# A change to a kernel

A Trainium2 kernel in raw Bass for eight cores. Each change is traced through the code before it is run; then its result is given, and at the end why.

## The inputs

From the reference program:

~~~python
kernel_name = 'mk_cond_resid_d4_seqx_r8_21c12e'
~~~

The reference program's inputs, by name, type and shape, before any split over the cores:

~~~text
x: float32 [8, 128, 512]
itok_B_3_7: int32 [8]
itok_B_1_14: int32 [8]
itok_Bx16_0_63: int32 [8, 16]
itok_B_207_1644: int32 [8]
itok_B_0_23: int32 [8]
L0_cond_weight: float32 [8, 512, 512]
L1_cond_weight: float32 [16, 512, 512]
L2_cond_Wq: float32 [4096, 512]
L2_cond_Wk: float32 [1024, 512]
L2_cond_Wv: float32 [1024, 512]
L2_cond_Wo: float32 [512, 4096]
L2_cond_q_norm_w: float32 [128]
L2_cond_k_norm_w: float32 [128]
L2_cond_k_cache: float32 [64, 32, 8, 128]
L2_cond_v_cache: float32 [64, 32, 8, 128]
L3_cond_W: float32 [512, 512]
L3_cond_b: float32 [512]
L3_cond_lora_As: float32 [32, 512, 16]
L3_cond_lora_Bs: float32 [32, 16, 512]
~~~

## The kernel

This version passes the check below. Parts that the changes do not touch are left out, as marked.

~~~python
from contextlib import ExitStack
import numpy as np
import concourse.bass as bass
from concourse import mybir
F32 = mybir.dt.float32
F32R = mybir.dt.float32r
BF16 = mybir.dt.bfloat16
I32 = mybir.dt.int32
ALU = mybir.AluOpType
ACT = mybir.ActivationFunctionType
P = 128
NCORES = 8
S, C = 128, 512
KC = C // P
NL3 = 32
N, G, D = 8, 4, 128
H2 = D // 2
PAGES, PSIZE, NPP = 64, 32, 16
L = NPP * PSIZE
LC = L // P
NCH = LC + 1
KEYS = NCH * P
SCORES_AT = (P, P + KEYS)
PER_GATHER = 2
NGATHER = N // PER_GATHER
THETA, EPS = 10000.0, 1e-6
LORA_SCALING = 2.0
RANK = 16
UP_HL, UP_LH = 32, 64
STACK = UP_LH + RANK
MASKED = 1e30
PAGES_AT = 4
NIDS = PAGES_AT + LC + 1
PIECE = 1024
SLOTS = 7
TURNED_FIRST = (1, N - 1)
WARM_UP = 16
FIRST_SPLIT_KV = 3
EARLY = 2
MAGIC = 1.5 * 2.0**23
PI_1, PI_2 = 6.28125, float(np.float32(2 * np.pi - 6.28125))
PI_3 = float(2 * np.pi - 6.28125 - np.float32(2 * np.pi - 6.28125))
PI_DOWN = float(np.nextafter(np.float32(np.pi), np.float32(0)))
def piece_order():
    def q(g):
        return [("q", g, 0), ("q", g, 1)] if g < N else []
    def kv(g):
        return [("kv", g, 0)] if g < N else []
    def o(g):
        return [("o", g, 0), ("o", g, 1)] if 0 <= g < N else []
    order = kv(0) + q(0) + q(1)
    for n in range(N + 1):
        order += kv(n + 1) + q(n + 2) + o(n - 1)
    return order + [("w3", 0, 0), ("w3", 0, 1)]
ORDER = piece_order()
PIECE_AT = {p: i for i, p in enumerate(ORDER)}
def build(nc, x_t, ids, w0, w1, pieces, kv, norm_w, inv_freq, b3, lora_a, lora_b, out):
    with ExitStack() as ctx:
        def sb(name, shape, dt=F32):
            return ctx.enter_context(nc.sbuf_tensor(name, shape, dt))
        def sem(name):
            return ctx.enter_context(nc.semaphore(name))
# ... lines 63 to 88 left out
        mask = sb("mask", [P, KEYS], BF16)
        rope = sb("rope", [P, 4, D])
        ident = sb("ident", [P, P])
        junk = sb("junk", [P, G + 1, D], BF16)
        ids_sb = sb("ids_sb", [P, 3, NIDS], I32)
        scaled, rows_at = sb("scaled", [P, NIDS], I32), sb("rows_at", [P, NIDS], I32)
        tok_f, len_f, pos_f = sb("tok_f", [P, 1]), sb("len_f", [P, 1]), sb("pos_f", [P, 1])
        nw = qsin[:, 0:2, :]
        ifreq, angle, turns, part, quarter, wrap, sine, cosine = (tables[:, t, :] for t in range(8))
        powers = sb("powers", [P, 2, G])
        qss, kss = sb("qss", [P, 2, G]), sb("kss", [P, 2])
        eps = sb("eps", [P, G])
        one, exp_of_one = sb("one", [P, 1]), sb("exp_of_one", [P, 1])
        qss_e, kss_e = sb("qss_e", [P, G]), sb("kss_e", [P, 1])
        rq, rk = sb("rq", [P, 2, G]), sb("rk", [P, 2])
        shift, rows = sb("shift", [P, 2, G]), sb("rows", [P, 2, G])
        rrows, last_rrows = sb("rrows", [P, G]), sb("last_rrows", [P, G])
        flat = probs[:, :, :, :].rearrange("p a h k -> p (a h k)")
        w0_sb, w1_sb = flat[:, 0:KC * C], flat[:, KC * C:2 * KC * C]
        ps_s = ctx.enter_context(nc.psum_tensor("ps_s", [P, 3 * 512], F32))
        ps_a = [ctx.enter_context(nc.psum_tensor(f"ps_a{n}", [P, 512], F32)) for n in range(2)]
        ps_t = [ctx.enter_context(nc.psum_tensor(f"ps_t{n}", [P, 512], F32)) for n in range(2)]
        ps_o = ctx.enter_context(nc.psum_tensor("ps_o", [P, 512], F32))
        knew_t = ps_a[1][:, 2 * D:3 * D]
        x2_nat = ps_t[0][:, :]
        l0_chunk = [ps_s[:, 0:S], ps_s[:, C:C + S], ps_s[:, 2 * C:2 * C + S], ps_a[0][:, 0:S]]
        l1_chunk = [ps_t[0][:, 0:S], ps_t[1][:, 0:S], ps_o[:, 0:S], ps_s[:, 0:S]]
        down_bank = ps_s[0:STACK, C:C + S]
        y2_bank = [ps_o[:, 0:C // 2], ps_a[1][:, 0:C // 2]]
        x3_bank = [ps_t[0][:, 0:C // 2], ps_t[1][:, 0:C // 2]]
        y3_bank = [ps_a[0][:, 0:C // 2], ps_s[:, 0:C // 2]]
        ld_x, ld_ids, ld_norm, ld_freq, ld_b3 = (sem(n) for n in ("ld_x", "ld_ids", "ld_norm", "ld_freq", "ld_b3"))
        ld_w0, ld_w1, ld_a, ld_b = [sem("ld_w0_0"), sem("ld_w0_1")], [sem("ld_w1_0"), sem("ld_w1_1")], sem("ld_a"), sem("ld_b")
        w01_started, cache_started = sem("w01_started"), sem("cache_started")
        ld_ring = [sem(f"ld_ring{n}") for n in range(SLOTS)]
        ld_kv = [sem(f"ld_kv{n}") for n in range(NGATHER)]
        st_out = sem("st_out")
        const_set, id_made, key_made, ids_scaled, ids_made = (
            sem(n) for n in ("const_set", "id_made", "key_made", "ids_scaled", "ids_made"))
        tab, trig, sines, rope_made, mask_made = (sem(n) for n in ("tab", "trig", "sines", "rope_made", "mask_made"))
        l0_done, x1_made, l1_done, x2_made, x2_hi, x2_lo, x2_turned, x2_kept = (
# ... lines 130 to 133 left out
        kct_done, pt_done, qt_done, knt_done, pv_done = (
            sem(n) for n in ("kct_done", "pt_done", "qt_done", "knt_done", "pv_done"))
        s_read, q_sin, q_rot, k_sin, k_rot, y_added = (
            sem(n) for n in ("s_read", "q_sin", "q_rot", "k_sin", "k_rot", "y_added"))
        kct_hi, pt_hi, qt_hi, knt_hi, ot_hi, vn_hi = (
            sem(n) for n in ("kct_hi", "pt_hi", "qt_hi", "knt_hi", "ot_hi", "vn_hi"))
        kct_lo, pt_lo, qt_lo, knt_lo, ot_lo, vn_lo = (
            sem(n) for n in ("kct_lo", "pt_lo", "qt_lo", "knt_lo", "ot_lo", "vn_lo"))
        q_sq, k_sq, exp_done, last_rr, last_normed = (sem(n) for n in ("q_sq", "k_sq", "exp_done", "last_rr", "last_normed"))
        rq_e, rq_made, rk_e, rk_made, rr_made, normed, v_hi, v_lo = (
            sem(n) for n in ("rq_e", "rq_made", "rk_e", "rk_made", "rr_made", "normed", "v_hi", "v_lo"))
        x3_turned, x3_hi, x3_kept, x3_lo, bias_added, y3_done, fin_done = (
            sem(n) for n in ("x3_turned", "x3_hi", "x3_kept", "x3_lo", "bias_added", "y3_done", "fin_done"))
        w3_hi, w3_lo = sem("w3_hi"), [sem("w3_lo_0"), sem("w3_lo_1")]
        a_cleared, a_made, b_hi, b_lo, down_done, down_hi, down_lo = (
            sem(n) for n in ("a_cleared", "a_made", "b_hi", "b_lo", "down_done", "down_hi", "down_lo"))
        block = ctx.enter_context(nc.Block())
        def split_matmul(out_ap, left, right, start, stop):
            (lh, ll), (rh, rl) = left, right
            nc.tensor.matmul(out_ap, lh, rh, start=start, stop=False)
            nc.tensor.matmul(out_ap, lh, rl, start=False, stop=False)
            return nc.tensor.matmul(out_ap, ll, rh, start=False, stop=stop)
        def steps(step):
            for n in range(-1, N + 1):
                step(n, lambda m, n=n: 0 <= n + m < N)
        def piece(kind, g, h=0):
            return ring[:, PIECE_AT[kind, g, h] % SLOTS, :]
        def piece_in(eng, kind, g, h=0):
            i = PIECE_AT[kind, g, h]
            eng.wait_ge(ld_ring[i % SLOTS], 16 * (i // SLOTS + 1))
        def cached(g, which):
            lo = (g % PER_GATHER * 2 + which) * D
            return cache[:, g // PER_GATHER, :, lo:lo + D]
        def cache_in(eng, g):
            eng.wait_ge(ld_kv[g // PER_GATHER], 16 * LC)
        def wo_split(g, h):
            return (woh[:, h, :], wol[:, h, :]) if g < N - 2 else (wqh[:, g % 2, h, :], wql[:, g % 2, h, :])
        def heads_split(g):
            return (oth[:, :], otl[:, :]) if g < N - 2 else (qth[:, (g + 1) % 2, :], qtl[:, (g + 1) % 2, :])
        def q_parts(g):
            return 2 if g < EARLY else 1
        def q_count(g, part=None):
            return sum(q_parts(i) for i in range(g)) + (q_parts(g) if part is None else part + 1)
        def q_heads(g, part):
            n = G // q_parts(g)
            return slice(part * n * D, (part + 1) * n * D)
        def heads_of(g, part):
            n = G // q_parts(g)
            return slice(part * n, (part + 1) * n)
        def q_bank(g, part):
            return (ps_t[1] if g < EARLY and part == 0 else ps_a[0])[:, q_heads(g, part)]
        def by_head(bank):
            return bank.rearrange("p (h d) -> p h d", d=D)
        def qt_bank(g, part):
            return (ps_t[1] if part else ps_o)[:, q_heads(g, part)]
        def pt_bank(g, c):
            return ps_s[:, (c - 2) * C:(c - 1) * C] if g == N - 1 and c >= 2 else ps_t[(c + 1) % 2][:, :]
        def cols(k):
            return slice(k * S, (k + 1) * S)
        def half(h):
            return slice(h * C // 2, (h + 1) * C // 2)
        @block.sync
        def _(sp):
            def load(i):
                kind, g, h = ORDER[i]
                if i >= SLOTS:
                    was, wg, wh = ORDER[i - SLOTS]
                    if was == "kv":
                        sp.wait_ge(kv_done, wg + 1) if wg < FIRST_SPLIT_KV else sp.wait_ge(wkv_lo, wg + 1 - FIRST_SPLIT_KV)
                    else:
                        sp.wait_ge((wq_lo if was == "q" else wo_lo)[wh], wg + 1)
                sp.dma_start(ring[:, i % SLOTS, :], pieces[i, :, :]).then_inc(ld_ring[i % SLOTS], 16)
            sp.dma_start(ids_sb[:, :, :], ids).then_inc(ld_ids, 16)
# ... lines 207 to 221 left out
            sp.wait_ge(st_out, 32)
        @block.gpsimd
        def _(pool):
            def low(out_ap, in_ap, hi_ap, s):
                return pool.tensor_tensor(out_ap, in_ap, hi_ap.bitcast(F32), ALU.subtract).then_inc(s, 1)
            def gather(out_ap, table, col, s, n=P, started=None):
                pool.indirect_dma_start(out_ap, None, table, bass.IndirectOffsetOnAxis(rows_at[0:n, col:col + 1], 0),
                                        engine_sem=started).then_inc(s, 16)
            pool.memset(ident[:, :], 0.0).then_inc(const_set, 1)
            pool.memset(powers[:, 0, :], -0.5).then_inc(const_set, 1)
            pool.memset(powers[:, 1, :], -1.0).then_inc(const_set, 1)
            pool.memset(eps[:, :], D * EPS).then_inc(const_set, 1)
            pool.memset(one[:, :], 1.0).then_inc(const_set, 1)
            pool.iota(tok_f[:, :], [[0, 1]], base=0, channel_multiplier=1,
                      allow_small_or_imprecise_dtypes=True).then_inc(key_made, 1)
            pool.iota(key_f[:, :], [[1, L]], base=0, channel_multiplier=0,
                      allow_small_or_imprecise_dtypes=True).then_inc(key_made, 1)
            pool.wait_ge(const_set, 5)
            pool.affine_select(out=ident[:, :], in_=ident[:, :], compare_op=ALU.not_equal, fill=1.0, base=0,
                               pattern=[[-1, P]], channel_multiplier=1).then_inc(id_made, 1)
            pool.wait_ge(ids_made, 1)
            for h in range(2):
                gather(w0_sb[:, h * PIECE:(h + 1) * PIECE], w0[h], 0, ld_w0[h])
            for h in range(2):
                gather(w1_sb[:, h * PIECE:(h + 1) * PIECE], w1[h], 1, ld_w1[h], started=w01_started if h else None)
            def gather_cache(n, c):
                gather(cache[:, n, c, :], kv[n], PAGES_AT + c, ld_kv[n], started=cache_started if (n, c) == (0, LC - 1) else None)
            chunks = [(n, c) for n in range(NGATHER) for c in range(LC)]
            def gather_caches(count):
                for _ in range(count):
                    gather_cache(*chunks.pop(0))
            gather_caches(2 * LC + 1)
            def wq_low(g, h):
                pool.wait_ge(wq_hi, 2 * g + h + 1)
                if 0 < g < 4:
                    pool.wait_ge(wq_lo[h], g)
                low(wql[:, g % 2, h, :], piece("q", g, h), wqh[:, g % 2, h, :], wq_lo[h])
            def wo_low(g, h):
                pool.wait_ge(wo_hi, 2 * g + h + 1)
                hi, lo = wo_split(g, h)
                low(lo, piece("o", g, h), hi, wo_lo[h])
            def step(n, has):
                par, nxt = n % 2, (n + 1) % 2
                def query_norm(g, part=0):
                    at, count, buf = heads_of(g, part), q_count(g, part), g % 2
                    pool.wait_ge(q_sq, count)
                    if g > 1:
                        pool.wait_ge(s_read, 2 * (g - 1))
                    if g > 0:
                        pool.wait_ge(rq_made, q_count(g - 1))
                    pool.tensor_tensor(qss_e[:, at], qss[:, buf, at], eps[:, at], ALU.add).then_inc(rq_e, 1)
                    pool.wait_ge(rq_e, count)
                    pool.tensor_tensor(rq[:, buf, at], qss_e[:, at], powers[:, 0, at], ALU.pow).then_inc(rq_made, 1)
                def key_norm():
                    pool.wait_ge(k_sq, n + 2)
                    if has(0):
                        pool.wait_ge(rk_made, n + 1)
                        pool.wait_ge(k_rot, n + 1)
                    pool.tensor_tensor(kss_e[:, :], kss[:, nxt:nxt + 1], eps[:, 0:1], ALU.add).then_inc(rk_e, 1)
                    pool.wait_ge(rk_e, n + 2)
                    pool.tensor_tensor(rk[:, nxt:nxt + 1], kss_e[:, :], powers[:, 0, 0:1], ALU.pow).then_inc(rk_made, 1)
                def normalise(pair):
                    cut = slice(2 * pair, 2 * pair + 2)
                    pool.wait_ge(exp_done, G * n + 2 * pair + 2)
                    if n > 0 or pair:
                        pool.wait_ge(normed, 2 * n + pair)
                    pool.tensor_tensor(rrows[:, cut], rows[:, par, cut], powers[:, 1, cut], ALU.pow).then_inc(rr_made, 1)
                    pool.wait_ge(rr_made, 2 * n + pair + 1)
                    pool.tensor_tensor(probs[:, par, cut, :], probs[:, par, cut, :],
                                       rrows[:, cut].unsqueeze(2).to_broadcast([P, 2, KEYS]), ALU.mult).then_inc(normed, 1)
                def values_low():
                    pool.wait_ge(v_hi, n + 1)
                    low(vl[:, par, 0:LC, :], cached(n, 1), vh[:, par, 0:LC, :], v_lo)
                if n == -1:
                    key_norm()
                    gather_caches(LC)
                    query_norm(0, 0)
                    wq_low(1, 0)
                elif n == 0:
                    key_norm()
                    query_norm(0, 1)
                    normalise(0)
                    wq_low(2, 1)
                    query_norm(1, 0)
                    normalise(1)
                    query_norm(1, 1)
                    values_low()
                    gather_caches(1)
                elif n == 1:
                    values_low()
                    key_norm()
                    normalise(0)
                    wq_low(3, 0)
                    query_norm(2)
                    normalise(1)
                elif n < N:
                    wo_low(n - 2, 1)
                    values_low()
                    normalise(0)
                    if has(1):
                        key_norm()
                        query_norm(n + 1)
                        normalise(1)
                    if has(2):
                        wq_low(n + 2, 1)
                    if n in (2, 3):
                        gather_caches(1)
                    if n == N - 2:
                        gather(a_sb[:, :], lora_a, 2, ld_a)
                        pool.wait_ge(rope_made, 1)
                        gather(b_sb, lora_b, 3, ld_b, STACK)
                    if n == N - 1:
                        wo_low(N - 2, 1)
                        pool.wait_ge(qt_done, q_count(N - 1))
                        pool.memset(a_stack, 0.0).then_inc(a_cleared, 1)
                        pool.wait_ge(a_cleared, 1)
                        pool.wait_ge(ld_a, 16)
                        for at in (0, UP_HL, UP_LH):
                            pool.tensor_copy(a_stack[:, :, at:at + RANK],
                                             a_sb[:, :].rearrange("p (k r) -> p k r", r=RANK)).then_inc(a_made, 1)
                        wo_low(N - 1, 1)
# ... lines 343 to 346 left out
            pool.wait_ge(b_hi, 1)
            hl = slice(UP_HL, UP_HL + RANK)
            low(b_split[hl, :], b_sb[hl, :], b_split[hl, :], b_lo)
            pool.wait_ge(b_lo, 1)
            pool.wait_ge(ld_b3, 16)
            for h in range(2):
                pool.wait_ge(y_added, N - 1 + h)
                pool.tensor_tensor(biased[:, half(h)], acc[:, half(h)], b3_sb[:, half(h)], ALU.add).then_inc(bias_added, 1)
        @block.scalar
        def _(act):
            def high(out_ap, in_ap, s):
                return nc.scalar.activation(out_ap, in_ap, ACT.Copy).then_inc(s, 1)
            def wq_high(g, h):
                piece_in(act, "q", g, h)
                if g > 1:
                    act.wait_ge(q_done, q_count(g - 2))
                high(wqh[:, g % 2, h, :], piece("q", g, h), wq_hi)
            def wkv_high(g):
                piece_in(act, "kv", g)
                if g > FIRST_SPLIT_KV:
                    act.wait_ge(kv_done, g)
                high(kvh[:, :], piece("kv", g), wkv_hi)
            def wo_high(g, h):
                piece_in(act, "o", g, h)
                if g >= N - 2:
                    act.wait_ge(q_done, q_count(g))
                elif g > 0:
                    act.wait_ge(wo_done, g)
                high(wo_split(g, h)[0], piece("o", g, h), wo_hi)
            def w3_high(h):
                piece_in(act, "w3", 0, h)
                act.wait_ge(wo_done, N - 2)
                high(w3h[:, h, :], piece("w3", 0, h), w3_hi)
            act.wait_ge(trig, 1)
            nc.scalar.activation(sine, angle, ACT.Sin).then_inc(sines, 1)
            nc.scalar.activation(cosine, quarter, ACT.Sin).then_inc(sines, 1)
            act.wait_ge(const_set, 5)
            nc.scalar.activation(exp_of_one[:, :], one[:, :], ACT.Exp)
            for h in range(2):
                wq_high(0, h)
            for h in range(2):
                act.wait_ge(x2_made, KC // 2 * (h + 1))
                high(x2th[:, half(h)], x2t[:, half(h)], x2_hi)
            def step(n, has):
                par, nxt = n % 2, (n + 1) % 2
                def keys_high(g):
                    act.wait_ge(kct_done, g + 1)
                    if g > 1:
                        act.wait_ge(s_done, 2 * (g - 1))
                    high(kth[:, g % 2, 0:L], ps_t[0][:, :], kct_hi)
                def values_high():
                    cache_in(act, n)
                    if has(-2):
                        act.wait_ge(pv_done, n - 1)
                    high(vh[:, par, 0:LC, :], cached(n, 1), v_hi)
                def exp(h):
                    act.wait_ge(s_read, 2 * n + h // 2 + 1)
                    row = probs[:, par, h, :]
                    nc.scalar.activation(row, row, ACT.Exp, bias=shift[:, par, h:h + 1], scale=-1.0,
                                         accum_out=rows[:, par, h:h + 1]).then_inc(exp_done, 1)
                def query_squares(part):
                    act.wait_ge(q_sin, q_count(n + 1, part))
                    if has(0):
                        act.wait_ge(rq_made, q_count(n))
                    at = heads_of(n + 1, part)
                    for i, h in enumerate(range(at.start, at.stop)):
                        last = nc.scalar.activation(junk[:, h, :], q_bank(n + 1, part)[:, i * D:(i + 1) * D], ACT.Square,
                                                    accum_out=qss[:, nxt, h:h + 1])
                    last.then_inc(q_sq, 1)
                def key_squares():
                    act.wait_ge(kv_done, n + 2)
                    if has(0):
                        act.wait_ge(rk_made, n + 1)
                    nc.scalar.activation(junk[:, G, :], ps_a[1][:, 0:D], ACT.Square,
                                         accum_out=kss[:, nxt:nxt + 1]).then_inc(k_sq, 1)
                def probs_high(c):
                    act.wait_ge(pt_done, NCH * (n - 1) + c + 1)
                    high(pth[:, c % 3, :], pt_bank(n - 1, c), pt_hi)
                def queries_high(g, part=0):
                    act.wait_ge(qt_done, q_count(g, part))
                    high(qth[:, g % 2, q_heads(g, part)], qt_bank(g, part), qt_hi)
                def new_key_high():
                    act.wait_ge(knt_done, n + 2)
                    high(kth[:, nxt, L:KEYS], knew_t, knt_hi)
                def new_value_high():
                    act.wait_ge(knt_lo, n + 2)
                    high(vh[:, nxt, LC, :], ps_a[1][:, D:2 * D], vn_hi)
                if n == -1:
                    key_squares()
# ... lines 436 to 462 left out
                else:
# ... lines 464 to 476 left out
                    if has(0):
                        if has(-2):
                            act.wait_ge(normed, 2 * (n - 1))
                        for h in range(2):
                            exp(h)
# ... lines 482 to 538 left out
        def _(dve):
            def low(out_ap, in_ap, hi_ap, s):
                return nc.vector.tensor_tensor(out_ap, in_ap, hi_ap.bitcast(F32), ALU.subtract).then_inc(s, 1)
            dve.wait_ge(ld_ids, 16)
            nc.vector.tensor_tensor(scaled[:, :], ids_sb[:, 0, :], ids_sb[:, 1, :], ALU.mult).then_inc(ids_scaled, 1)
            dve.wait_ge(ids_scaled, 1)
            nc.vector.tensor_tensor(rows_at[:, :], scaled[:, :], ids_sb[:, 2, :], ALU.add).then_inc(ids_made, 1)
            count = [0]
            def link(ins):
                count[0] += 1
                ins.then_inc(tab, 1)
                dve.wait_ge(tab, count[0])
# ... lines 551 to 567 left out
            def wq_low(g, h):
                dve.wait_ge(wq_hi, 2 * g + h + 1)
                if 0 < g < 4:
                    dve.wait_ge(wq_lo[h], g)
                low(wql[:, g % 2, h, :], piece("q", g, h), wqh[:, g % 2, h, :], wq_lo[h])
            def wo_low(g, h):
                dve.wait_ge(wo_hi, 2 * g + h + 1)
                hi, lo = wo_split(g, h)
                low(lo, piece("o", g, h), hi, wo_lo[h])
# ... lines 577 to 579 left out
            def turn_table(out_ap, trig_ap, norm_ap, negated):
                if negated:
                    return nc.vector.scalar_tensor_tensor(out_ap, trig_ap, -1.0, norm_ap, ALU.mult, ALU.mult)
                return nc.vector.tensor_tensor(out_ap, trig_ap, norm_ap, ALU.mult)
# ... lines 584 to 591 left out
            for k in range(KC):
                dve.wait_ge(l0_done, k + 1)
                nc.vector.tensor_tensor(x1t[:, cols(k)], l0_chunk[k], x0t[:, cols(k)], ALU.add).then_inc(x1_made, 1)
            wq_low(0, 0)
            for k in range(KC):
                dve.wait_ge(l1_done, k + 1)
                nc.vector.tensor_tensor(x2t[:, cols(k)], l1_chunk[k], x1t[:, cols(k)], ALU.add).then_inc(x2_made, 1)
            for h in range(2):
                dve.wait_ge(x2_hi, h + 1)
                low(x2tl[:, half(h)], x2t[:, half(h)], x2th[:, half(h)], x2_lo)
            wq_low(0, 1)
            dve.wait_ge(mask_made, 1)
            dve.wait_ge(rope_made, 1)
            def step(n, has):
                par, nxt = n % 2, (n + 1) % 2
                def shifts(pair):
                    dve.wait_ge(rq_made, q_count(n, pair % q_parts(n)))
                    dve.wait_ge(s_done, 2 * n + pair + 1)
                    for h in (2 * pair, 2 * pair + 1):
                        at_s = SCORES_AT[h % 2]
                        last = nc.vector.tensor_tensor_reduce(
                            probs[:, par, h, :], ps_s[:, at_s:at_s + KEYS], mask[:, :], rq[:, par, h:h + 1], 3.0e38,
                            ALU.add, ALU.min, shift[:, par, h:h + 1])
                    last.then_inc(s_read, 1)
                def probs_low(c):
                    dve.wait_ge(pt_hi, NCH * (n - 1) + c + 1)
                    low(ptl[:, c % 3, :], pt_bank(n - 1, c), pth[:, c % 3, :], pt_lo)
                def table(which, lo, width, at):
                    return rope[:, which, lo:lo + width].unsqueeze(1).to_broadcast([P, at.stop - at.start, width])
                def keys_low():
                    dve.wait_ge(kct_hi, n + 2)
                    low(ktl[:, nxt, 0:L], ps_t[0][:, :], kth[:, nxt, 0:L], kct_lo)
                def query_rotation(part=0):
                    g, at = n + 1, heads_of(n + 1, part)
                    dve.wait_ge(q_done, q_count(g, part))
                    if has(0):
                        dve.wait_ge(qt_done, q_count(n))
                    q, rot, turned = by_head(q_bank(g, part)), qrot[:, at, :], qsin[:, at, :]
                    nc.vector.tensor_tensor(rot, q, table(0, 0, D, at), ALU.mult)
                    nc.vector.tensor_tensor(turned[:, :, 0:H2], q[:, :, H2:D], table(1, 0, H2, at), ALU.mult)
                    nc.vector.tensor_tensor(turned[:, :, H2:D], q[:, :, 0:H2], table(1, H2, H2, at), ALU.mult).then_inc(q_sin, 1)
                    dve.wait_ge(q_sin, q_count(g, part))
                    nc.vector.tensor_tensor(rot, rot, turned, ALU.add).then_inc(q_rot, 1)
                def key_rotation():
                    dve.wait_ge(rk_made, n + 2)
                    if has(0):
                        dve.wait_ge(knt_done, n + 1)
                    k, f = ps_a[1], rk[:, nxt:nxt + 1]
                    nc.vector.scalar_tensor_tensor(krot[:, :], k[:, 0:D], f, rope[:, 2, :], ALU.mult, ALU.mult)
                    nc.vector.scalar_tensor_tensor(ksin[:, 0:H2], k[:, H2:D], f, rope[:, 3, 0:H2], ALU.mult, ALU.mult)
                    nc.vector.scalar_tensor_tensor(ksin[:, H2:D], k[:, 0:H2], f, rope[:, 3, H2:D], ALU.mult, ALU.mult)\
                        .then_inc(k_sin, 1)
                    dve.wait_ge(k_sin, n + 2)
                    nc.vector.tensor_tensor(krot[:, :], krot[:, :], ksin[:, :], ALU.add).then_inc(k_rot, 1)
                def queries_low(g, part=0):
                    dve.wait_ge(qt_hi, q_count(g, part))
                    at = q_heads(g, part)
                    low(qtl[:, g % 2, at], qt_bank(g, part), qth[:, g % 2, at], qt_lo)
                def new_key_low():
                    dve.wait_ge(knt_hi, n + 2)
                    low(ktl[:, nxt, L:KEYS], knew_t, kth[:, nxt, L:KEYS], knt_lo)
                def new_value_low():
                    dve.wait_ge(vn_hi, n + 2)
                    low(vl[:, nxt, LC, :], ps_a[1][:, D:2 * D], vh[:, nxt, LC, :], vn_lo)
                def last_normalise(h):
                    dve.wait_ge(exp_done, G * n + h + 1)
                    nc.vector.reciprocal(last_rrows[:, h:h + 1], rows[:, par, h:h + 1]).then_inc(last_rr, 1)
                    dve.wait_ge(last_rr, h - 1)
                    nc.vector.tensor_scalar(probs[:, par, h, :], probs[:, par, h, :], last_rrows[:, h:h + 1], None, ALU.mult)\
                        .then_inc(last_normed, 1)
                def result_add(g):
                    dve.wait_ge(wo_done, g + 1)
                    dve.wait_ge(y_added, g) if g > 0 else dve.wait_ge(x2_kept, 1)
                    nc.vector.tensor_tensor(acc[:, :], ps_o[:, :], acc[:, :], ALU.add).then_inc(y_added, 1)
                if n == -1:
                    key_rotation()
                    query_rotation(0)
                    keys_low()
                    queries_low(0)
                    new_key_low()
                    query_rotation(1)
                    new_value_low()
                elif n == 0:
                    shifts(0)
                    queries_low(0, 1)
                    wq_low(1, 1)
                    key_rotation()
                    shifts(1)
                    query_rotation(0)
                    keys_low()
                    queries_low(1)
                    new_key_low()
                    query_rotation(1)
                    wq_low(2, 0)
                    new_value_low()
                else:
                    if has(0):
                        if has(-2):
                            dve.wait_ge(pt_done, NCH * (n - 1))
                        shifts(0)
                    if n == 1:
                        queries_low(1, 1)
                    if has(1):
                        keys_low()
                        if n + 1 >= FIRST_SPLIT_KV:
                            dve.wait_ge(wkv_hi, n + 2 - FIRST_SPLIT_KV)
                            low(kvl[:, :], piece("kv", n + 1), kvh[:, :], wkv_lo)
                        query_rotation()
                    if n in TURNED_FIRST:
                        for c in range(2):
                            probs_low(c)
                    if has(0):
                        shifts(1)
                    if n == N - 1:
                        for c in (2, 3):
                            probs_low(c)
                        last_normalise(2)
# ... lines 709 to 716 left out
                        probs_low(2)
                    if n == N:
                        result_add(N - 3)
                        probs_low(2)
                    if has(2) and n > 1:
                        wq_low(n + 2, 0)
                    if has(1):
                        if n > 1:
                            result_add(n - 2)
                            probs_low(2)
                        key_rotation()
                    if n != N - 1:
                        for c in range(3, NCH):
                            probs_low(c)
                    if n == N:
                        wo_low(N - 1, 0)
                    if has(1):
                        queries_low(n + 1)
                        new_key_low()
                        wo_low(n - 1, 0)
                    dve.wait_ge(ot_hi, n)
                    hi, lo = heads_split(n - 1)
                    low(lo, ps_a[0][:, :], hi, ot_lo)
                    if has(1):
                        new_value_low()
# ... lines 742 to 745 left out
            for h in range(2):
                dve.wait_ge(wo_done, N - 1 + h)
                nc.vector.tensor_tensor(acc[:, half(h)], y2_bank[h], acc[:, half(h)], ALU.add).then_inc(y_added, 1)
            for h in range(2):
                dve.wait_ge(x3_hi, h + 1)
                dve.wait_ge(x3_kept, h + 1)
                low(x3tl[:, half(h)], x3t[:, half(h)], x3th[:, half(h)], x3_lo)
            dve.wait_ge(down_hi, 1)
            lh = slice(UP_LH, UP_LH + RANK)
            nc.vector.scalar_tensor_tensor(down[lh, :], down_bank[lh, :], LORA_SCALING, down[lh, :].bitcast(F32),
                                           ALU.mult, ALU.subtract).then_inc(down_lo, 1)
            for h in range(2):
                dve.wait_ge(bias_added, h + 1)
                dve.wait_ge(y3_done, h + 1)
                nc.vector.tensor_tensor(fin[:, half(h)], y3_bank[h], biased[:, half(h)], ALU.add).then_inc(fin_done, 1)
        @block.tensor
        def _(pe):
            def layer(chunk, w, loads, xt, made, done):
                for k in range(KC):
                    if made is not None:
                        pe.wait_ge(made, k + 1)
                    if k % 2 == 0:
                        pe.wait_ge(loads[k // 2], 16)
                    for o in range(KC):
                        last = nc.tensor.matmul(chunk[o], w[:, k * C + o * P:k * C + (o + 1) * P], xt[:, cols(k)],
                                                start=k == 0, stop=k == KC - 1)
                        if k == KC - 1:
                            last.then_inc(done, 1)
# ... lines 774 to 779 left out
            def head_out(g, h, bank, columns):
                if h % 2 == 0:
                    pe.wait_ge(wo_lo[h // 2], g + 1)
                hi, lo = wo_split(g, h // 2)
                w = slice(h % 2 * C + columns.start, h % 2 * C + columns.stop)
                head = [part[:, h * S:(h + 1) * S] for part in heads_split(g)]
                return split_matmul(bank, head, (hi[:, w], lo[:, w]), h == 0 and g < N - 1, h == G - 1 and g != N - 2)
            def x3_turn(h):
                pe.wait_ge(y_added, N - 1 + h)
                for k in range(2):
                    last = nc.tensor.transpose(x3_bank[h][:, cols(k)], acc[:, cols(2 * h + k)], ident[:, :])
                last.then_inc(x3_turned, 1)
            def last_heads(g, b, heads=range(G)):
                pe.wait_ge(ot_lo, g + 1)
                if g == N - 2:
                    pe.wait_ge(vn_lo, N) if b else pe.wait_ge(y_added, N - 2)
                for h in heads:
                    if (g, b, h) == (N - 1, 1, G // 2):
                        x3_turn(0)
                    last = head_out(g, h, y2_bank[b], half(b))
                if g == N - 1:
                    last.then_inc(wo_done, 1)
            def step(n, has):
                par, nxt, prev = n % 2, (n + 1) % 2, (n - 1) % 2
                def scores(pair):
                    pe.wait_ge(qt_lo, q_count(n, pair % q_parts(n)))
                    for h in (2 * pair, 2 * pair + 1):
                        q = (qth[:, par, h * S:(h + 1) * S], qtl[:, par, h * S:(h + 1) * S])
                        at_s = SCORES_AT[h % 2]
                        edge = 512 * (at_s // 512 + 1) - at_s
                        for lo, hi in ((0, edge), (edge, KEYS)):
                            if h == 0 and hi == KEYS:
                                pe.wait_ge(knt_lo, n + 1)
                            last = split_matmul(ps_s[:, at_s + lo:at_s + hi], q,
                                                (kth[:, par, lo:hi], ktl[:, par, lo:hi]), True, True)
                    last.then_inc(s_done, 1)
                def cached_keys(g):
                    cache_in(pe, g)
                    if g > 2:
                        pe.wait_ge(pt_lo, NCH * (g - 2))
                    elif g == 2:
                        pe.wait_ge(kct_lo, g)
                    elif g == 1:
                        pe.wait_ge(x2_kept, 1)
                    for c in range(LC):
                        last = nc.tensor.transpose(ps_t[0][:, c * P:(c + 1) * P], cached(g, 0)[:, c, :], ident[:, :])
                    last.then_inc(kct_done, 1)
                def queries():
                    if has(-2):
                        pe.wait_ge(ot_lo, n - 1)
                    elif has(0):
                        pe.wait_ge(q_rot, q_count(n))
                        pe.wait_ge(q_sq, q_count(n))
                    for part in range(q_parts(n + 1)):
                        at = q_heads(n + 1, part)
                        if n == 0 and part == 0:
                            pe.wait_ge(qt_lo, q_count(0))
                        for k in range(KC):
                            if k % 2 == 0:
# ... lines 839 to 847 left out
                def queries_turn(g, part=0):
                    pe.wait_ge(q_rot, q_count(g, part))
                    if g > EARLY:
                        pe.wait_ge(y_added, g - 2)
                    elif g > 0:
                        pe.wait_ge(qt_lo, q_count(g - 1))
                    if part:
                        pe.wait_ge(q_sq, q_count(g, 0))
                    at = heads_of(g, part)
                    bank = qt_bank(g, part)
# ... lines 858 to 860 left out
                def new_key_turn():
                    pe.wait_ge(k_rot, n + 2)
                    nc.tensor.transpose(knew_t, krot[:, :], ident[:, :]).then_inc(knt_done, 1)
                def new_keys():
# ... lines 865 to 881 left out
                def probs_turn(c):
                    if c >= 2:
                        pe.wait_ge(s_read, 2 * N) if n == N else chunk_read(c - 2)
                    for h in range(G):
                        last = nc.tensor.transpose(pt_bank(n - 1, c)[:, h * S:(h + 1) * S],
                                                   probs[:, prev, h, c * P:(c + 1) * P], ident[:, :])
                    last.then_inc(pt_done, 1)
                def chunk_read(c):
                    pe.wait_ge(pt_lo, NCH * (n - 1) + c + 1)
                def values(c):
                    chunk_read(c)
                    last = split_matmul(ps_a[0][:, :], (vh[:, prev, c, :], vl[:, prev, c, :]),
                                        (pth[:, c % 3, :], ptl[:, c % 3, :]), c == 0, c == NCH - 1)
                    if c == NCH - 1:
                        last.then_inc(pv_done, 1)
                def project(heads):
                    pe.wait_ge(ot_lo, n - 1)
                    if not has(1):
                        pe.wait_ge(y_added, n - 2)
                    for h in heads:
                        last = head_out(n - 2, h, ps_o[:, :], slice(0, C))
                    if heads[-1] == G - 1:
                        last.then_inc(wo_done, 1)
                def first_turns():
                    pe.wait_ge(normed, 2 * n if has(0) else 2 * n - 1)
                    if not has(0):
                        pe.wait_ge(last_normed, 2)
                    if has(-2):
                        pe.wait_ge(pt_lo, NCH * (n - 1))
                    else:
                        pe.wait_ge(qt_lo, q_count(n))
                    probs_turn(0)
                    if has(1):
                        pe.wait_ge(kct_lo, n + 2)
                    probs_turn(1)
# ... lines 917 to 925 left out
                elif n == 0:
# ... lines 927 to 930 left out
                    new_keys()
                    pe.wait_ge(s_read, 1)
                    scores(1)
                    queries()
# ... lines 935 to 937 left out
                else:
                    if has(0):
                        pe.wait_ge(kct_lo, n + 1)
                        pe.wait_ge(s_read, 2 * n)
                        scores(0)
                    if n == 1:
# ... lines 944 to 952 left out
                    if has(0):
                        pe.wait_ge(s_read, 2 * n + 1)
                        scores(1)
                    if n not in TURNED_FIRST:
# ... lines 957 to 966 left out
                    if has(1):
                        pe.wait_ge(q_rot, q_count(n + 1))
                        pe.wait_ge(q_sq, q_count(n + 1))
                    else:
                        pe.wait_ge(ot_lo, n - 1)
# ... lines 972 to 993 left out
            def base(h, b, x, w):
                for k in (2 * h, 2 * h + 1):
                    at = k % 2 * C
                    nc.tensor.matmul(y3_bank[b], x[:, cols(k)], w[:, h, at + half(b).start:at + half(b).stop],
                                     start=k == 0 and x is x3th and w is w3h, stop=False)
            def lora_down(h):
                pe.wait_ge(x3_kept, h + 1)
                for k in (2 * h, 2 * h + 1):
                    last = nc.tensor.matmul(down_bank, a_stack[:, k, :], x3t[:, cols(k)], start=k == 0, stop=k == KC - 1)
                if h == 1:
                    last.then_inc(down_done, 1)
            def lora_up(b):
                pe.wait_ge(b_lo, 1)
                pe.wait_ge(down_lo, 1)
                nc.tensor.matmul(y3_bank[b], down[:, :], b_split[:, half(b)], start=False, stop=True).then_inc(y3_done, 1)
# ... lines 1009 to 1034 left out
def kernel(x, itok_B_3_7, itok_B_1_14, itok_Bx16_0_63, itok_B_207_1644, itok_B_0_23, L0_cond_weight, L1_cond_weight,
# ... lines 1036 to 1039 left out
    def flip(w):
        w = np.asarray(w)
        lead, o, k = w.shape[:-2], w.shape[-2], w.shape[-1] // P
        w = w.reshape(*lead, o, k, P)
        return np.moveaxis(w, (-1, -2, -3), (-3, -2, -1)).reshape(*lead, P, k * o)
    def halves(w):
        return w.reshape(*w.shape[:-1], 2, PIECE)
# ... lines 1047 to 1058 left out
    rows_per_id = np.tile(np.array([P, P, P, RANK] + [PSIZE] * LC + [0], np.int32), (P, 1))
# ... lines 1060 to 1072 left out
    def own(b):
        page_cols = np.repeat(pages[b].reshape(LC, P // PSIZE), PSIZE, axis=1).T
        ids = [np.repeat(i[b:b + 1], P)[:, None] for i in (id0, id1, id3, id3)]
        ids = np.concatenate(ids + [page_cols, np.repeat(lens[b:b + 1], P)[:, None]], axis=1)
        return {"x_t": flip(np.asarray(x)[b]), "ids": np.stack([ids, rows_per_id, row_in_id], axis=1)}
    sent = [{f"in_{name}": np.ascontiguousarray(a) for name, a in {**own(b), **same}.items()} for b in range(NCORES)]
    nc = bacc.Bacc("TRN2", target_bir_lowering=False, num_devices=1)
    t = {name: nc.dram_tensor(name, a.shape, mybir.dt.from_np(a.dtype), kind="ExternalInput").ap() for name, a in sent[0].items()}
    out = nc.dram_tensor("out", (S, C), F32, kind="ExternalOutput").ap()
# ... lines 1082 to 1089 left out
~~~

## The check

Each version is built for the chip and then run in the instruction-level simulator with its race detector on. The run must end, and the outputs must be finite and agree with the reference within bounds. A version can fail by a data race, a semaphore race, a deadlock, NaN or inf, wrong values, a read of memory that it has not written, or a refusal by the build. The simulator fills memory that was never written with NaN and refuses most reads of bytes that still belong to an earlier tile.

## Change 1, to the kernel above

~~~diff
--- before.py
+++ after.py
@@ -37,6 +37,7 @@
 WARM_UP = 16
 FIRST_SPLIT_KV = 3
 EARLY = 2
+SINGLE_NORMS = 3
 MAGIC = 1.5 * 2.0**23
 PI_1, PI_2 = 6.28125, float(np.float32(2 * np.pi - 6.28125))
 PI_3 = float(2 * np.pi - 6.28125 - np.float32(2 * np.pi - 6.28125))
@@ -95,13 +96,12 @@
         tok_f, len_f, pos_f = sb("tok_f", [P, 1]), sb("len_f", [P, 1]), sb("pos_f", [P, 1])
         nw = qsin[:, 0:2, :]
         ifreq, angle, turns, part, quarter, wrap, sine, cosine = (tables[:, t, :] for t in range(8))
-        powers = sb("powers", [P, 2, G])
-        qss, kss = sb("qss", [P, 2, G]), sb("kss", [P, 2])
-        eps = sb("eps", [P, G])
+        power = sb("power", [P, G + 1])
+        squares, squares_e, norms = (sb(n, [P, 2, G + 1]) for n in ("squares", "squares_e", "norms"))
+        qss, rq = squares[:, :, 0:G], norms[:, :, 0:G]
+        eps = sb("eps", [P, G + 1])
         one, exp_of_one = sb("one", [P, 1]), sb("exp_of_one", [P, 1])
-        qss_e, kss_e = sb("qss_e", [P, G]), sb("kss_e", [P, 1])
-        rq, rk = sb("rq", [P, 2, G]), sb("rk", [P, 2])
-        shift, rows = sb("shift", [P, 2, G]), sb("rows", [P, 2, G])
+        shift = sb("shift", [P, 2, G])
         rrows, last_rrows = sb("rrows", [P, G]), sb("last_rrows", [P, G])
         flat = probs[:, :, :, :].rearrange("p a h k -> p (a h k)")
         w0_sb, w1_sb = flat[:, 0:KC * C], flat[:, KC * C:2 * KC * C]
@@ -110,6 +110,7 @@
         ps_t = [ctx.enter_context(nc.psum_tensor(f"ps_t{n}", [P, 512], F32)) for n in range(2)]
         ps_o = ctx.enter_context(nc.psum_tensor("ps_o", [P, 512], F32))
         knew_t = ps_a[1][:, 2 * D:3 * D]
+        rows = ps_a[1][:, 3 * D:3 * D + 2 * G].rearrange("p (a h) -> p a h", h=G)
         x2_nat = ps_t[0][:, :]
         l0_chunk = [ps_s[:, 0:S], ps_s[:, C:C + S], ps_s[:, 2 * C:2 * C + S], ps_a[0][:, 0:S]]
         l1_chunk = [ps_t[0][:, 0:S], ps_t[1][:, 0:S], ps_o[:, 0:S], ps_s[:, 0:S]]
@@ -147,6 +148,8 @@
         w3_hi, w3_lo = sem("w3_hi"), [sem("w3_lo_0"), sem("w3_lo_1")]
         a_cleared, a_made, b_hi, b_lo, down_done, down_hi, down_lo = (
             sem(n) for n in ("a_cleared", "a_made", "b_hi", "b_lo", "down_done", "down_hi", "down_lo"))
+        def key_norm_in(eng, g):
+            eng.wait_ge(rk_made, g + 1) if g < SINGLE_NORMS else eng.wait_ge(rq_made, q_count(g))
         block = ctx.enter_context(nc.Block())
         def split_matmul(out_ap, left, right, start, stop):
             (lh, ll), (rh, rl) = left, right
@@ -228,15 +231,14 @@
                 pool.indirect_dma_start(out_ap, None, table, bass.IndirectOffsetOnAxis(rows_at[0:n, col:col + 1], 0),
                                         engine_sem=started).then_inc(s, 16)
             pool.memset(ident[:, :], 0.0).then_inc(const_set, 1)
-            pool.memset(powers[:, 0, :], -0.5).then_inc(const_set, 1)
-            pool.memset(powers[:, 1, :], -1.0).then_inc(const_set, 1)
+            pool.memset(power[:, :], -0.5).then_inc(const_set, 1)
             pool.memset(eps[:, :], D * EPS).then_inc(const_set, 1)
             pool.memset(one[:, :], 1.0).then_inc(const_set, 1)
             pool.iota(tok_f[:, :], [[0, 1]], base=0, channel_multiplier=1,
                       allow_small_or_imprecise_dtypes=True).then_inc(key_made, 1)
             pool.iota(key_f[:, :], [[1, L]], base=0, channel_multiplier=0,
                       allow_small_or_imprecise_dtypes=True).then_inc(key_made, 1)
-            pool.wait_ge(const_set, 5)
+            pool.wait_ge(const_set, 4)
             pool.affine_select(out=ident[:, :], in_=ident[:, :], compare_op=ALU.not_equal, fill=1.0, base=0,
                                pattern=[[-1, P]], channel_multiplier=1).then_inc(id_made, 1)
             pool.wait_ge(ids_made, 1)
@@ -269,23 +271,29 @@
                         pool.wait_ge(s_read, 2 * (g - 1))
                     if g > 0:
                         pool.wait_ge(rq_made, q_count(g - 1))
-                    pool.tensor_tensor(qss_e[:, at], qss[:, buf, at], eps[:, at], ALU.add).then_inc(rq_e, 1)
+                    pool.tensor_tensor(squares_e[:, buf, at], qss[:, buf, at], eps[:, at], ALU.add).then_inc(rq_e, 1)
                     pool.wait_ge(rq_e, count)
-                    pool.tensor_tensor(rq[:, buf, at], qss_e[:, at], powers[:, 0, at], ALU.pow).then_inc(rq_made, 1)
+                    pool.tensor_tensor(rq[:, buf, at], squares_e[:, buf, at], power[:, at], ALU.pow).then_inc(rq_made, 1)
                 def key_norm():
                     pool.wait_ge(k_sq, n + 2)
                     if has(0):
                         pool.wait_ge(rk_made, n + 1)
                         pool.wait_ge(k_rot, n + 1)
-                    pool.tensor_tensor(kss_e[:, :], kss[:, nxt:nxt + 1], eps[:, 0:1], ALU.add).then_inc(rk_e, 1)
+                    pool.tensor_tensor(squares_e[:, nxt, G:], squares[:, nxt, G:], eps[:, G:], ALU.add).then_inc(rk_e, 1)
                     pool.wait_ge(rk_e, n + 2)
-                    pool.tensor_tensor(rk[:, nxt:nxt + 1], kss_e[:, :], powers[:, 0, 0:1], ALU.pow).then_inc(rk_made, 1)
+                    pool.tensor_tensor(norms[:, nxt, G:], squares_e[:, nxt, G:], power[:, G:], ALU.pow).then_inc(rk_made, 1)
+                def both_norms():
+                    g = n + 1
+                    pool.wait_ge(q_sq, q_count(g))
+                    pool.wait_ge(k_sq, g + 1)
+                    pool.wait_ge(s_read, 2 * (g - 1))
+                    pool.wait_ge(k_rot, g - 1)
+                    pool.wait_ge(rq_made, q_count(g - 1))
+                    pool.tensor_tensor(squares_e[:, nxt, :], squares[:, nxt, :], eps[:, :], ALU.add).then_inc(rq_e, 1)
+                    pool.wait_ge(rq_e, q_count(g))
+                    pool.tensor_tensor(norms[:, nxt, :], squares_e[:, nxt, :], power[:, :], ALU.pow).then_inc(rq_made, 1)
                 def normalise(pair):
                     cut = slice(2 * pair, 2 * pair + 2)
-                    pool.wait_ge(exp_done, G * n + 2 * pair + 2)
-                    if n > 0 or pair:
-                        pool.wait_ge(normed, 2 * n + pair)
-                    pool.tensor_tensor(rrows[:, cut], rows[:, par, cut], powers[:, 1, cut], ALU.pow).then_inc(rr_made, 1)
                     pool.wait_ge(rr_made, 2 * n + pair + 1)
                     pool.tensor_tensor(probs[:, par, cut, :], probs[:, par, cut, :],
                                        rrows[:, cut].unsqueeze(2).to_broadcast([P, 2, KEYS]), ALU.mult).then_inc(normed, 1)
@@ -319,8 +327,7 @@
                     values_low()
                     normalise(0)
                     if has(1):
-                        key_norm()
-                        query_norm(n + 1)
+                        both_norms()
                         normalise(1)
                     if has(2):
                         wq_low(n + 2, 1)
@@ -380,7 +387,7 @@
             act.wait_ge(trig, 1)
             nc.scalar.activation(sine, angle, ACT.Sin).then_inc(sines, 1)
             nc.scalar.activation(cosine, quarter, ACT.Sin).then_inc(sines, 1)
-            act.wait_ge(const_set, 5)
+            act.wait_ge(const_set, 4)
             nc.scalar.activation(exp_of_one[:, :], one[:, :], ACT.Exp)
             for h in range(2):
                 wq_high(0, h)
@@ -416,9 +423,9 @@
                 def key_squares():
                     act.wait_ge(kv_done, n + 2)
                     if has(0):
-                        act.wait_ge(rk_made, n + 1)
+                        key_norm_in(act, n)
                     nc.scalar.activation(junk[:, G, :], ps_a[1][:, 0:D], ACT.Square,
-                                         accum_out=kss[:, nxt:nxt + 1]).then_inc(k_sq, 1)
+                                         accum_out=squares[:, nxt, G:]).then_inc(k_sq, 1)
                 def probs_high(c):
                     act.wait_ge(pt_done, NCH * (n - 1) + c + 1)
                     high(pth[:, c % 3, :], pt_bank(n - 1, c), pt_hi)
@@ -604,6 +611,12 @@
             dve.wait_ge(rope_made, 1)
             def step(n, has):
                 par, nxt = n % 2, (n + 1) % 2
+                def row_scale(pair):
+                    cut = slice(2 * pair, 2 * pair + 2)
+                    dve.wait_ge(exp_done, G * n + 2 * pair + 2)
+                    if n > 0:
+                        dve.wait_ge(normed, 2 * (n - 1) + pair + 1)
+                    nc.vector.reciprocal(rrows[:, cut], rows[:, par, cut]).then_inc(rr_made, 1)
                 def shifts(pair):
                     dve.wait_ge(rq_made, q_count(n, pair % q_parts(n)))
                     dve.wait_ge(s_done, 2 * n + pair + 1)
@@ -633,10 +646,10 @@
                     dve.wait_ge(q_sin, q_count(g, part))
                     nc.vector.tensor_tensor(rot, rot, turned, ALU.add).then_inc(q_rot, 1)
                 def key_rotation():
-                    dve.wait_ge(rk_made, n + 2)
+                    key_norm_in(dve, n + 1)
                     if has(0):
                         dve.wait_ge(knt_done, n + 1)
-                    k, f = ps_a[1], rk[:, nxt:nxt + 1]
+                    k, f = ps_a[1], norms[:, nxt, G:]
                     nc.vector.scalar_tensor_tensor(krot[:, :], k[:, 0:D], f, rope[:, 2, :], ALU.mult, ALU.mult)
                     nc.vector.scalar_tensor_tensor(ksin[:, 0:H2], k[:, H2:D], f, rope[:, 3, 0:H2], ALU.mult, ALU.mult)
                     nc.vector.scalar_tensor_tensor(ksin[:, H2:D], k[:, 0:H2], f, rope[:, 3, H2:D], ALU.mult, ALU.mult)\
@@ -676,6 +689,7 @@
                     queries_low(0, 1)
                     wq_low(1, 1)
                     key_rotation()
+                    row_scale(0)
                     shifts(1)
                     query_rotation(0)
                     keys_low()
@@ -683,6 +697,7 @@
                     new_key_low()
                     query_rotation(1)
                     wq_low(2, 0)
+                    row_scale(1)
                     new_value_low()
                 else:
                     if has(0):
@@ -696,6 +711,9 @@
                         if n + 1 >= FIRST_SPLIT_KV:
                             dve.wait_ge(wkv_hi, n + 2 - FIRST_SPLIT_KV)
                             low(kvl[:, :], piece("kv", n + 1), kvh[:, :], wkv_lo)
+                    if has(0):
+                        row_scale(0)
+                    if has(1):
                         query_rotation()
                     if n in TURNED_FIRST:
                         for c in range(2):
@@ -723,11 +741,14 @@
                     if has(1):
                         if n > 1:
                             result_add(n - 2)
+                            row_scale(1)
                             probs_low(2)
                         key_rotation()
                     if n != N - 1:
                         for c in range(3, NCH):
                             probs_low(c)
+                            if (n, c) == (1, 3):
+                                row_scale(1)
                     if n == N:
                         wo_low(N - 1, 0)
                     if has(1):
~~~

### Trace

1. The hunks in order.
- `SINGLE_NORMS = 3` is added.
- `powers` becomes `power` [P, 5]. `qss`/`kss` merge into `squares` [P, 2, 5], `rq`/`rk` into `norms`, the epsilon sums into `squares_e`. `eps` grows to 5 columns.
- `rows` leaves SBUF for `ps_a[1][:, 384:392]`, viewed as [P, 2, 4].
- `key_norm_in` picks `rk_made` or `rq_made`.
- Pool: one memset fewer; `const_set` is awaited at 4. The norms are rewritten and `both_norms` is new. `normalise` loses its `pow` and two waits.
- Scalar: `const_set` 4, a new gate and a new accumulator target in `key_squares`.
- Vector: new `row_scale` (reciprocal, increments `rr_made`), called at several places. `key_rotation` has a new gate and scalar.

2. Does `const_set` reach 4? The memsets of `ident`, `power`, `eps` and `one` each add 1, giving 4, and both printed waits ask for 4. Every column of `power` and `eps` is written by those full memsets, so `power[:, G:]` is defined.

3. Norm counts. `key_norm` runs at n = -1, 0, 1, for keys 0, 1, 2, raising `rk_made` to 3. `key_norm_in(dve, n + 1)` uses `rk_made` for g < 3. From n = 2, g = 3, `both_norms` runs. `q_count(3)` = 2 + 2 + 1 = 5: it waits `q_sq` 5, `k_sq` 4, `s_read` 4, `k_rot` 2, `rq_made` 4, raises `rq_e` to 5, then `rq_made` to 5. `key_rotation` at n = 2 waits `rq_made` 5. At n = 6, g = 7, the count is 9. All agree.

4. Is a slot overwritten early? `norms[:, 1, :]` for g = 3 replaces g = 1. Its query part was read by the two `shifts` of step 1 (`s_read` 4), its key part by `key_rotation` of key 1 (`k_rot` 2). Both are awaited. `squares[:, nxt, G:]` is rewritten only after `key_norm_in(act, n)`, later than the read of g = n - 1. The buffers hold.

5. Can the joined norm deadlock? `key_rotation` at n >= 2 now needs `q_sq` of query n + 1. That needs `q_sin`, incremented in `query_rotation`, which stands earlier on the Vector queue. No cycle shows in printed lines; the Scalar order between `query_squares` and later work is left out.

6. Row-scale counts. At n = 0, `row_scale(0)` waits `exp_done` 2 and gives `rr_made` 1; `row_scale(1)` waits 4 and gives 2. At n = 1 the waits are 6 and 8, the second call in the loop at c = 3. At n = 2..6 the second call follows `result_add`. At n = 7 only `row_scale(0)` runs, giving `rr_made` 15; Pool's `normalise(0)` asks for 2·7 + 0 + 1 = 15. Heads 2 and 3 use `last_normalise`. Counts close.

7. Did `normalise` lose a needed order? `rr_made` follows `exp_done` of both heads, so the removed `exp_done` wait is carried. `rrows[:, cut]` is rewritten after `normed` 2(n-1)+pair+1, which is that pair's previous `normalise`. For n = 3 and pair 0 that is `normed` 5, exactly step 2's first pair. The reuse is ordered.

8. Is `rows` in PSUM legal? The outputs are fp32 and written by Scalar, and Vector takes one PSUM input per reciprocal. Pool no longer reads `rows`, as it must not. Bytes 1536 to 1568 of the bank overlap neither `knew_t` (columns 256:384) nor `y2_bank[1]` (0:256). A `start=True` matmul in that bank clears only written bits, not data, and `rows` is never accumulated on by the PE. Data bytes survive.

9. Which engines use that bank meanwhile? The Trainium skill's PSUM page says two engines on one bank and quadrant collide even at disjoint columns, reads against reads included. The old code respects this: `new_value_high` waits `knt_lo`, not a data need of the bytes it reads in PSUM, and `query_squares` waits `q_sin`. Now each `exp(h)` writes `ps_a[1]` through `accum_out=rows[...]`, yet its printed wait is only `s_read` (plus `normed` 2(n-1) from n = 2).

10. Step 0 by hand. `exp(0)` may begin at `s_read` 1, incremented by Vector's `shifts(0)`. PE calls `new_keys()` for key 1 before `pe.wait_ge(s_read, 1)` and `scores(1)`; its products land in `ps_a[1]`, since `key_squares` reads `ps_a[1][:, 0:D]` after `kv_done`. The Scalar order at n = 0 is left out, so both placements are tested.
- If `exp(0)` precedes `key_squares`, Scalar has not awaited `kv_done` 2 there by a printed line, and no printed PE wait before `new_keys` names `exp_done`. The Scalar write of `rows` and PE's writes to the bank are unordered.
- If `key_squares` precedes `exp(0)`, then `k_sq` 2 leads through `key_norm` to `rk_made` 2, and Vector's `key_rotation` reads `ps_a[1]` three times. It stands after `shifts(0)`, which released `exp(0)`. Neither waits for the other: `key_rotation` awaits `rk_made` and `knt_done`, while `exp(0)` awaits `s_read` 1.
A hidden wait on `k_sin`, or something behind it, could separate the second pair.

11. The second pair of heads. `exp(2)` starts at `s_read` 2, after `key_rotation` in Vector order. That rotation has raised `k_rot` to 2, which alone releases `new_key_turn`: `nc.tensor.transpose(knew_t, krot[:, :], ident[:, :])` writes `ps_a[1]`. Its call site is left out, but the printed body has no wait on `exp_done`. This is another possible overlap of PE and Scalar in the bank.

12. Does `row_scale` itself bring order? It waits on `exp_done` and reads the bank on Vector, after `key_rotation` at n = 0. It orders Vector after Scalar, and Pool after that. It does not hold `key_rotation`, which was issued earlier, nor the PE before its writes to the bank. The gap from step 10 stays.

13. Weighing. Norm counts, slot reuse and the reciprocal path close. The moved `rows` does not: its accumulator writes share a bank with key projections, rotation reads and key transposes, and the printed semaphores leave at least one pair unordered in either step-0 arrangement. The forecast is a PSUM bank conflict, reported as a race, with the left-out Scalar and PE lines as the remaining doubt.

Verdict before the run: it fails with a data race (chance of passing: 24 in 100).

### Result

The version failed with a data race.

~~~text
PsumBankConflict: PSUM bank conflict (core 0): DVE READ(ps_a1) and the earlier Activation WRITE(ps_a1) both use PSUM bank 4, partitions 0-31, and nothing orders them: the earlier instruction is Activation instruction #25 and engine DVE is only synchronized with Activation instructions through #23.
Prior Instruction I-448 : ACT Activation wait:S[s_read]>=1 out=[dt.float32@probs_set+640:[[5120, 128], [1, 640]], dt.float32@ps_a1_set+385:[[512, 128], [1, 1]]] in=[dt.float32@probs_set+640:[[5120, 128], [1, 640]], dt.float32@shift_set+1:[[8, 128], [1, 1]], -1, 0] func=ActivationFunctionType.Exp  update:S[exp_done]++1
Current Instruction I-990 : DVE TensorScalarPtr wait:S[knt_done]>=1 out=[dt.float32@krot_set:[[128, 128], [1, 128]]] in=[dt.float32@ps_a1_set:[[512, 128], [1, 128]], dt.float32@norms_set+9:[[10, 128], [1, 1]], dt.float32@rope_set+256:[[512, 128], [1, 128]]] op0=AluOpType.mult reverse0=False op1=AluOpType.mult reverse1=False apply_transpose=False is_tensor_scalar_addr=False is_scalar_tensor_tensor=True is_tensor_tensor_scan=False negate_second_output=False 
~~~

## Trying a fix

Step 10's second pair is the fault: I-448, `exp(1)` through `accum_out=rows[...]` (offset 385), against I-990, the `krot` product of `key_rotation`. Both use `ps_a1`, bank 4; DVE knows Activation only through #23, not #25. Returning only `rows` to SBUF also removes step 11's PE conflict.

~~~diff
--- before.py
+++ after.py
@@ -102,5 +102,5 @@
         eps = sb("eps", [P, G + 1])
         one, exp_of_one = sb("one", [P, 1]), sb("exp_of_one", [P, 1])
-        shift = sb("shift", [P, 2, G])
+        shift, rows = sb("shift", [P, 2, G]), sb("rows", [P, 2, G])
         rrows, last_rrows = sb("rrows", [P, G]), sb("last_rrows", [P, G])
         flat = probs[:, :, :, :].rearrange("p a h k -> p (a h k)")
@@ -111,5 +111,4 @@
         ps_o = ctx.enter_context(nc.psum_tensor("ps_o", [P, 512], F32))
         knew_t = ps_a[1][:, 2 * D:3 * D]
-        rows = ps_a[1][:, 3 * D:3 * D + 2 * G].rearrange("p (a h) -> p a h", h=G)
         x2_nat = ps_t[0][:, :]
         l0_chunk = [ps_s[:, 0:S], ps_s[:, C:C + S], ps_s[:, 2 * C:2 * C + S], ps_a[0][:, 0:S]]
~~~

With `rows` in SBUF, no `exp` or `row_scale` touches bank 4, and `normed` already orders reuse of each `rows` half. The listed small buffers take 48 fp32 words per partition against 45 before the change, so space should suffice. The joined norms and Vector reciprocals stay. The remaining risk is a fault the first report hid, likely a deadlock between `row_scale` and left-out Scalar lines, but the printed order shows none. Chance of passing: 86 in 100.

The patched version passed the check.

The run confirms that the bank conflict is gone and that no second fault shows; the patched version was not run on a chip. The patch cures the fault, because it removes the Scalar write and Vector read of `rows` from PSUM. It gives up only the placement of `rows` there; the joined norms and Vector reciprocals stay. "step 11's PE conflict" was a possible overlap that no run reported. The feared deadlock did not appear.

## Why change 1 failed

The Trainium skill's PSUM page gives the deciding rule: different engines' accesses to one bank and quadrant must be ordered, even at disjoint columns. Before the change `rows` lay in SBUF, so `exp` never touched `ps_a[1]`. At n = 0 `row_scale(0)` waits for the exponentials, but stands behind `key_rotation`. On a chip an overlap gives `PSUM_COLLISION`, status 1004, and wrong data for colliding reads (not run).

The trace in hindsight. The forecast was right, by the right cause; step 10's second arrangement names the reported pair of engines and the `key_rotation` read, with `exp(0)` where the message has `exp(1)`, released by the same `s_read` 1.

Step 3 is false: "`q_count(3)` = 2 + 2 + 1 = 5" omits query 3's own part; it is 6. So `both_norms` awaits `q_sq` 6 and `rq_made` 5 (not 4), raises `rq_e` and `rq_made` to 6, and `key_rotation` at n = 2 waits for 6. "At n = 6, g = 7, the count is 9" should be 10. The counts still agree.

Steps 5, 10 and 11 rested partly on left-out lines. The first result settles that no hidden wait orders `exp(1)` and that `key_rotation` either way. The pass of the patched version bears out step 5, which saw no cycle. Step 11's PE overlap was not reported; the patched version does not have it, since `exp` writes no PSUM there.

To carry over. When a small accumulator output moves from SBUF into spare columns of a PSUM bank, check every other engine's access to that bank and quadrant for a semaphore order against the new write and the new reads, not just overlap of columns.
